# A change to a kernel

A Trainium2 kernel in raw Bass. Each change is traced through the code before it is run; then its result is given, and at the end why.

## The inputs

From the reference program:

~~~python
kernel_name = 'mk_cond_seq_d4_seqx_r8_fd9f0c'
~~~

The reference program's inputs, by name, type and shape:

~~~text
x: float32 [32, 32, 128]
condB_theta: float32 [32]
condB_phi: float32 [32]
itok_B_34_63: int32 [32]
fside_Bx16xSxS_0: float32 [32, 16, 32, 32]
itok_B_0_15: int32 [32]
condB_gatescore: float32 [32]
mask_Bx1xSxS_bk0: bool [32, 1, 32, 32]
L1_cond_W_ada: float32 [128, 256]
L1_cond_b_ada: float32 [256]
L1_cond_Wq: float32 [128, 128]
L1_cond_bq: float32 [128]
L1_cond_Wk: float32 [128, 128]
L1_cond_bk: float32 [128]
L1_cond_Wv: float32 [128, 128]
L1_cond_bv: float32 [128]
L1_cond_Wo: float32 [128, 128]
L1_cond_bo: float32 [128]
L1_cond_W1: float32 [128, 512]
L1_cond_b1: float32 [512]
L1_cond_W2: float32 [512, 128]
L1_cond_b2: float32 [128]
L1_cond_g2: float32 [128]
L1_cond_beta2: float32 [128]
L2_cond_down_W: float32 [32, 128]
L2_cond_down_b: float32 [32]
L2_cond_up_W: float32 [128, 32]
L2_cond_up_b: float32 [128]
L2_cond_expert_W: float32 [16, 32, 32]
L2_cond_expert_b: float32 [16, 32]
L2_cond_domain_emb: float32 [16, 32]
L2_cond_ln_gamma: float32 [128]
L2_cond_ln_beta: float32 [128]
L3_cond_Wq: float32 [128, 128]
L3_cond_bq: float32 [128]
L3_cond_Wk: float32 [128, 128]
L3_cond_bk: float32 [128]
L3_cond_Wv: float32 [128, 128]
L3_cond_bv: float32 [128]
L3_cond_Wo: float32 [128, 128]
L3_cond_bo: float32 [128]
L3_cond_W1: float32 [128, 512]
L3_cond_b1: float32 [512]
L3_cond_W2: float32 [512, 128]
L3_cond_b2: float32 [128]
L3_cond_gamma1: float32 [128]
L3_cond_beta1: float32 [128]
L3_cond_gamma2: float32 [128]
L3_cond_beta2: float32 [128]
~~~

## The kernel

This version passes the check below. Parts that the changes do not touch are left out, as marked.

~~~python
from contextlib import ExitStack
import numpy as np
import concourse.bass as bass
from concourse import mybir
F32 = mybir.dt.float32
BF16 = mybir.dt.bfloat16
I32 = mybir.dt.int32
U8 = mybir.dt.uint8
ALU = mybir.AluOpType
ACT = mybir.ActivationFunctionType
AX = mybir.AxisListType
B, S, D, F, H = 32, 32, 128, 512, 16
DH = D // H
P = 128
CHUNKS = 4
HB = B // CHUNKS
TOK = HB * S
TILES = TOK // P
TB = P // S
G = D // 32
J = 32 // DH
FC = F // P
A, E = 32, 16
EPS = 1e-5
MASKED = -1e30
MAGIC = 12582912.0
TWO_PI_HI = 6.28125
TWO_PI_LO = 2 * np.pi - TWO_PI_HI
PI_BELOW = 3.1415925
NSTAT = 6
LAYER_STEPS = ["transposes_in", "features_in", "project_qk", "residual_in", "spread_k", "copy_q", "scores",
               "softmax", "subtract", "project_v", "exps", "spread_v", "transpose_probs", "context",
               "recip", "normalise", "attn_out", "middle", "rstd_mid", "norm_mid", "residual_mid", "transposes_mid",
               "features_mid", "ffn_in", "gelu", "ffn_out", "after_ffn"]
ADAPTER_STEPS = ["adapter_transposes", "adapter_residual", "adapter_features", "adapter_down",
                 "adapter_gelu", "adapter_expert", "adapter_bias", "adapter_up", "adapter_out",
                 "adapter_rstd", "adapter_norm", "rstd_in3", "norm_in3"]
STEPS = [(name, 1) for name in ["rotate", "rstd_in1", "modulate", "scale_mask"] + LAYER_STEPS] \
    + [(name, 2) for name in ADAPTER_STEPS] + [(name, 3) for name in LAYER_STEPS]
TURNS = (
# ... lines 41 to 44 left out
COLS = {}
# ... lines 46 to 50 left out
NCOLS = sum(w for _, w in COLS.values())
ROWS = ["ada_scale", "ada_shift", "bo1", "b21", "up_b", "ln_g", "ln_b", "bo3", "b23"]
CONSTS = {}
# ... lines 54 to 58 left out
NCONSTS = sum(w for _, w in CONSTS.values())
# ... lines 60 to 62 left out
    def put(name, value):
        at, width = CONSTS[name]
        c[:, at:at + width] = value
# ... lines 66 to 78 left out
def cond_seq(nc, x, fside, mask, cols, rows, consts, w_ada, w1, w3, experts, up_wT, scalars, steps,
             domains, out):
    with ExitStack() as ctx:
        def sb(name, shape, dt=F32):
            return ctx.enter_context(nc.sbuf_tensor(name, shape, dt))
        def sem(name):
            return ctx.enter_context(nc.semaphore(name))
# ... lines 86 to 96 left out
        def col(name):
            at, width = COLS[name]
            return cols_sb[:, at:at + width]
        def row(name):
            return rows_sb[:, ROWS.index(name), :]
        def const(name, rows_=P):
            at, width = CONSTS[name]
            return const_sb[0:rows_, at:at + width]
        ident = const("ident")
        wq, wk, wv, wo, wf1, wf2 = ({} for _ in range(6))
        for layer in (1, 3):
# ... lines 108 to 117 left out
        emb = sb("emb", [P, P])
        ada_seq = sb("ada_seq", [P, 2 * D])
        of_token = sb("of_token", [P, B, S])
        hot = sb("hot", [E + 1, 6, B])
        wselT = sb("wselT", [A, B, A])
        ebias = sb("ebias", [A, B])
        bo_all = sb("bo_all", [P, 2, D])
        half_pow = sb("half_pow", [P, TILES])
        mask_b = sb("mask_b", [P, B, S], BF16)
        ident_b = sb("ident_b", [P, P], BF16)
        causal_b = sb("causal_b", [P, S], BF16)
        def each(name, shape, dt=F32):
            return [sb(f"{name}_{c}", shape, dt) for c in range(CHUNKS)]
        xin = each("xin", [P, TILES, D])
        xrot = each("xrot", [P, TILES, D])
        res = each("res", [P, TILES, D])
        res_b = each("res_b", [P, TILES, D])
        mid = each("mid", [P, TILES, D])
        mid_b = each("mid_b", [P, TILES, D])
        post = each("post", [P, TILES, D])
        post_b = each("post_b", [P, TILES, D])
        norm = each("norm", [P, TILES, D])
        stats = each("stats", [P, TILES, NSTAT])
        mv = each("mv", [P, TILES, 2])
        rstd = each("rstd", [P, TILES])
        feat = each("feat", [P, TOK])
        qT = each("qT", [P, TOK])
        ks = each("ks", [P, J, HB, S])
        vs = each("vs", [P, HB, J, 32])
        bias = sb("bias", [P, B, J, S])
        sc = each("sc", [P, HB, J, S])
        peak = each("peak", [P, HB, J])
        pt = each("pt", [P, HB, J, S])
        rsum = each("rsum", [P, TOK])
        ctxT = each("ctxT", [P, TOK])
        act = [k[:, :, :, :].rearrange("p j b s -> p (j b s)").rearrange("p (c n) -> p c n", c=FC) for k in ks]
        hid = [t[0:A, :] for t in ctxT]
        hid2 = [t[0:A, :] for t in rsum]
        ps = [ctx.enter_context(nc.psum_tensor(f"ps_{c}", [P, 4 * TOK], F32)) for c in range(CHUNKS)]
        def slot(c, i, width=TOK):
            return ps[c][:, i * TOK:i * TOK + width]
        def slot_tiles(c, i):
            return slot(c, i).rearrange("p (t n) -> p t n", t=TILES)
        (consts_in, cols_in, ada_rows_in, rows_in, wada_in, small_in, steps_in, up_in, expert_in,
         mask_in, out_done) = (
            sem(n) for n in ("consts_in", "cols_in", "ada_rows_in", "rows_in", "wada_in", "small_in",
                             "steps_in", "up_in", "expert_in", "mask_in", "out_done"))
        w_in = {1: sem("w1_in"), 3: sem("w3_in")}
        x_in = [sem("x_in_0"), sem("x_in_rest")]
        bias_in = [sem(f"bias_in_{c}") for c in range(CHUNKS)]
        (pool_setup, angles_set, sin_set, rot_spread, rot_set, emb_angle, emb_silu, emb_set,
         dve_steps, hot_set, sel_made, sel_set, bo_made, bo_set, small_set, seq_made) = (
            sem(n) for n in ("pool_setup", "angles_set", "sin_set", "rot_spread", "rot_set", "emb_angle",
                             "emb_silu", "emb_set", "dve_steps", "hot_set", "sel_made",
                             "sel_set", "bo_made", "bo_set", "small_set", "seq_made"))
        def per_chunk(name):
            return [sem(f"{name}_{c}") for c in range(CHUNKS)]
        (mask_scaled, ada_made, modulated, transposed, feat_ready, stats_done, scale_made, normed, projected,
         k_spread, q_copied, v_spread, scored, softmax_steps, subtracted, exped, prob_T, ctx_made,
         recip_made, ctx_ready, tokens_made, mid_ready, res_b_ready, mid_b_ready, ffn1_made, ffn_act, post_ready,
         adapter_made, down_act, adapter_steps) = (
            per_chunk(n) for n in ("mask_scaled", "ada_made", "modulated", "transposed", "feat_ready", "stats_done",
                                   "scale_made", "normed", "projected", "k_spread", "q_copied", "v_spread", "scored",
                                   "softmax_steps", "subtracted", "exped", "prob_T", "ctx_made", "recip_made",
                                   "ctx_ready", "tokens_made", "mid_ready", "res_b_ready", "mid_b_ready",
                                   "ffn1_made", "ffn_act", "post_ready", "adapter_made", "down_act",
                                   "adapter_steps"))
        def upto(layer, count, each_layer):
            return (layer // 2) * each_layer + count
        TRANSPOSE = {"in1": 1, "mid1": 2, "adapter": 3, "in3": 4, "mid3": 5}
        PRODUCT = {"attn1": 1, "ffn1": 2, "up": 3, "attn3": 4, "ffn3": 5}
        NORM = {"in1": 0, "mid1": 1, "adapter": 2, "in3": 3, "mid3": 4}
        NORMED = {"mid1": 1, "in3": 2, "mid3": 3}
        MIDDLE = {"mid1": 1, "adapter": 2, "mid3": 3}
        STAT_STEPS = 2 * TILES
        SCALE_STEPS = 2
        def rows_of(tensor, c, b0=0, b1=HB):
            return tensor[c][:, b0:b1].rearrange("p b j s -> p (b j) s")
        def score_rows(c, b0=0, b1=HB):
            return ps[c][:, b0 * P:b1 * P].rearrange("p (n s) -> p n s", s=S)
        def peaks(c, b0=0, b1=HB):
            return peak[c][:, b0:b1, :].rearrange("p b j -> p (b j)").unsqueeze(2)\
                .to_broadcast([P, (b1 - b0) * J, S])
        LAST = CHUNKS - 1
        experts_ps, ebias_ps = ps[LAST][0:A, 0:A * B], ps[LAST][A:2 * A, 0:B]
        seq_ps = slot(2, 0)
        rot_ps, bo1_ps, bo3_ps = slot(1, 2, B // TB * 9), slot(1, 3, D), slot(0, 1, D)
        BANK = HB // 2
        SOFTMAX_STEPS = {1: 5, 3: 4}
        def run_steps(parts):
            done = [0] * CHUNKS
            for c in map(int, TURNS):
                name, layer = STEPS[done[c]]
                done[c] += 1
                if name in parts:
                    parts[name](layer, c)
        block = ctx.enter_context(nc.Block())
        @block.sync
        def _(sp):
            sp.dma_start(scalar_sb[:, :, :], scalars).then_inc(small_in, 16)
            sp.dma_start(const_sb[:, :], consts).then_inc(consts_in, 16)
# ... lines 219 to 222 left out
            sp.dma_start(cols_sb[:, :], cols).then_inc(cols_in, 16)
            sp.dma_start(w_sb[1][:, :], w1).then_inc(w_in[1], 16)
            sp.dma_start(rows_sb[:, 2:, :], rows[2:, :].partition_broadcast(P)).then_inc(rows_in, 16)
            for c in range(1, CHUNKS):
                sp.dma_start(xin[c][:, :, :], x[:, c * TILES:(c + 1) * TILES, :]).then_inc(x_in[1], 16)
            for g in range(G):
                sp.dma_start(mask_u8[g * S:(g + 1) * S, :, :], mask).then_inc(mask_in, 16)
            for c in range(CHUNKS):
                b0, b1 = c * HB, (c + 1) * HB
                sp.dma_start(bias[:, b0:b1], fside[:, b0:b1]).then_inc(bias_in[c], 16)
            sp.dma_start(w_sb[3][:, :], w3).then_inc(w_in[3], 16)
            for c in range(CHUNKS):
                sp.wait_ge(post_ready[c], 2 + TILES)
                dst = out.rearrange("(u b) s d -> (b s) u d", b=TB)[:, c * TILES:(c + 1) * TILES, :]
                sp.dma_start(dst, post[c][:, :, :]).then_inc(out_done, 16)
            sp.wait_ge(out_done, 16 * CHUNKS)
        @block.gpsimd
        def _(pool):
            pool.memset(half_pow[:, :], -0.5).then_inc(pool_setup, 1)
            pool.memset(emb[:, B:P], 0.0).then_inc(pool_setup, 1)
            pool.wait_ge(consts_in, 16)
            pool.tensor_copy(of_token[:, :, :],
                             ident[:, 0:B].unsqueeze(2).to_broadcast([P, B, S])).then_inc(pool_setup, 1)
            def norm_scale(which, c):
                pool.wait_ge(stats_done[c], (NORM[which] + 1) * STAT_STEPS)
                pool.tensor_scalar(rstd[c][:, :], mv[c][:, :, 1], EPS, 1.0, ALU.add, ALU.mult).then_inc(scale_made[c], 1)
                pool.wait_ge(scale_made[c], SCALE_STEPS * NORM[which] + 1)
                pool.tensor_tensor(rstd[c][:, :], rstd[c][:, :], half_pow[:, :], ALU.pow).then_inc(scale_made[c], 1)
            def scale_mask(c):
                b0, b1 = c * HB, (c + 1) * HB
                pool.wait_ge(mask_in, 16 * G)
                pool.memset(vs[c][:, :, :, :], 0.0).then_inc(mask_scaled[c], 1)
                pool.tensor_scalar(mask_b[:, b0:b1, :], mask_u8[:, b0:b1, :], MASKED, None,
                                   ALU.mult).then_inc(mask_scaled[c], 1)
            def add_row(dst, src, what):
                return pool.tensor_tensor(dst, src, what.unsqueeze(1).to_broadcast([P, TILES, D]), ALU.add)
            def residual_in(layer, c):
                pool.wait_ge(bo_set, layer // 2 + 1)
                if layer == 1:
                    pool.wait_ge(modulated[c], 4 + 2 * TILES)
                else:
                    pool.wait_ge(adapter_steps[c], 1 + 2 * TILES)
                add_row(res_b[c][:, :, :], res[c][:, :, :], bo_all[:, layer // 2, :]).then_inc(res_b_ready[c], 1)
            def residual_mid(layer, c):
                pool.wait_ge(mid_ready[c], MIDDLE[f"mid{layer}"])
                pool.wait_ge(rows_in, 16)
                add_row(mid_b[c][:, :, :], mid[c][:, :, :], row(f"b2{layer}")).then_inc(mid_b_ready[c], 1)
                if layer == 3:
                    t0 = c * TILES
                    gate = rot[:, t0:t0 + TILES, 8:9].to_broadcast([P, TILES, D])
                    for n, (what, op) in enumerate([(res[c][:, :, :], ALU.subtract), (gate, ALU.mult),
                                                    (res[c][:, :, :], ALU.add)]):
                        pool.wait_ge(mid_b_ready[c], upto(3, n + 1, 1))
                        pool.tensor_tensor(mid_b[c][:, :, :], mid_b[c][:, :, :], what,
                                           op).then_inc(mid_b_ready[c], 1)
            def subtract(layer, c):
                if layer == 1:
                    pool.wait_ge(softmax_steps[c], 4)
                    pool.tensor_tensor(rows_of(sc, c, BANK), rows_of(sc, c, BANK), peaks(c, BANK),
                                       ALU.subtract).then_inc(subtracted[c], 1)
            def adapter_residual(c):
                pool.wait_ge(post_ready[c], 1)
                add_row(post_b[c][:, :, :], post[c][:, :, :], row("up_b")).then_inc(post_ready[c], 1)
            run_steps({
                "rstd_in1": lambda layer, c: norm_scale("in1", c), "scale_mask": lambda layer, c: scale_mask(c),
                "residual_in": residual_in, "subtract": subtract,
                "rstd_mid": lambda layer, c: norm_scale(f"mid{layer}", c), "residual_mid": residual_mid,
                "adapter_residual": lambda layer, c: adapter_residual(c),
                "adapter_rstd": lambda layer, c: norm_scale("adapter", c),
                "rstd_in3": lambda layer, c: norm_scale("in3", c)})
        @block.scalar
        def _(sca):
# ... lines 295 to 304 left out
            sca.dma_start(expert_sb[E:E + 1, 0:A * A].rearrange("p (o a) -> p o a", o=A),
                          consts[0:A, at:at + A].unsqueeze(0)).then_inc(expert_in, 16)
            sca.dma_start(up_sb[:, :], up_wT).then_inc(up_in, 16)
            tables = ["silu"]
            def log_exp_tables():
                if tables[0] != "log_exp":
                    sca.preload_act_table_set("natural_log_exp_and_others")
                    tables[0] = "log_exp"
            log_exp_tables()
            def take_experts():
                sca.wait_ge(sel_made, 1)
                sca.copy(wselT[:, :, :].rearrange("a b o -> a o b"),
                         experts_ps.rearrange("a (o b) -> a o b", b=B)).then_inc(sel_set, 1)
                sca.copy(ebias[:, :], ebias_ps).then_inc(sel_set, 1)
            def features(which, c, at_slot, affine=None):
                sca.wait_ge(transposed[c], TRANSPOSE[which])
                sca.wait_ge(cols_in, 16)
                if affine:
                    ins = sca.activation(feat[c][:, :], slot(c, at_slot), ACT.Identity, scale=col(affine[0]),
                                         bias=col(affine[1]))
                else:
                    ins = sca.activation(feat[c][:, :], slot(c, at_slot), ACT.Copy)
                ins.then_inc(feat_ready[c], 1)
            def features_in(layer, c):
                features(f"in{layer}", c, 3, ("gin3", "bin3") if layer == 3 else None)
            def features_mid(layer, c):
                features(f"mid{layer}", c, 0, (f"g{layer}", f"beta{layer}"))
            def copy_q(layer, c):
                sca.wait_ge(cols_in, 16)
                sca.wait_ge(projected[c], upto(layer, 2, 3))
                sca.activation(qT[c][:, :], slot(c, 0), ACT.Identity, bias=col(f"bq{layer}")).then_inc(q_copied[c], 1)
            def spread_v(layer, c):
                sca.wait_ge(projected[c], upto(layer, 3, 3))
                sca.wait_ge(mask_scaled[c], 1)
                for g in range(G):
                    src = slot(c, 1)[g * 32:(g + 1) * 32, :].rearrange("p (n d) -> p n d", d=DH)
                    dst = vs[c][g * 32:(g + 1) * 32].rearrange("p b j f -> p (b j) f")
                    sca.copy(dst[:, :, g * DH:(g + 1) * DH], src).then_inc(v_spread[c], 1)
            def exps(layer, c):
                sca.wait_ge(softmax_steps[c], upto(layer, SOFTMAX_STEPS[layer], SOFTMAX_STEPS[1]))
                if layer == 1:
                    sca.wait_ge(subtracted[c], 1)
                log_exp_tables()
                sca.activation(rows_of(sc, c), rows_of(sc, c), ACT.Exp).then_inc(exped[c], 1)
            def recip(layer, c):
                sca.wait_ge(ctx_made[c], upto(layer, 1, 2))
                log_exp_tables()
                sca.activation(rsum[c][:, :], slot(c, 2), ACT.Ln).then_inc(recip_made[c], 1)
                sca.wait_ge(recip_made[c], upto(layer, 1, 2))
                sca.activation(rsum[c][:, :], rsum[c][:, :], ACT.Exp, scale=-1.0).then_inc(recip_made[c], 1)
            def gelu(layer, c):
                func = ACT.Gelu_apprx_sigmoid if layer == 1 else ACT.Gelu
                tables[0] = "gelu"
                for i in range(FC):
                    sca.wait_ge(ffn1_made[c], upto(layer, 2 * (i // 2) + 2, FC))
                    sca.activation(act[c][:, i, :], slot(c, i), func,
                                   bias=col(f"b1{layer}")[:, i:i + 1]).then_inc(ffn_act[c], 1)
            def adapter_gelu(c):
                sca.wait_ge(adapter_made[c], 1)
                tables[0] = "gelu"
                sca.activation(hid[c], slot(c, 0)[0:A, :], ACT.Gelu,
                               bias=col("down_b")[0:A, :]).then_inc(down_act[c], 1)
            run_steps({
                "rotate": lambda layer, c: take_experts() if c == LAST else None,
                "features_in": features_in, "copy_q": copy_q, "spread_v": spread_v, "exps": exps, "recip": recip,
                "features_mid": features_mid, "gelu": gelu,
                "adapter_features": lambda layer, c: features("adapter", c, 3),
                "adapter_gelu": lambda layer, c: adapter_gelu(c)})
        @block.tensor
        def _(pe):
            def transpose_tiles(src, c, at_slot, tile_ready=None):
                for t in range(TILES):
                    if tile_ready:
                        pe.wait_ge(tile_ready[0], tile_ready[1] + t)
                    last = pe.transpose(slot(c, at_slot)[:, t * P:(t + 1) * P], src[c][:, t, :], ident)
                last.then_inc(transposed[c], 1)
            pe.wait_ge(consts_in, 16)
            pe.wait_ge(sin_set, 1)
            pe.matmul(rot_ps, const("to_tokens", TB),
                      rot4[:, :, :].rearrange("p t c -> p (t c)"), start=True, stop=True).then_inc(rot_spread, 1)
            def choose_experts():
                pe.wait_ge(expert_in, 48)
                pe.wait_ge(hot_set, 1)
                for o in range(A):
                    pe.matmul(experts_ps[:, o * B:(o + 1) * B], expert_sb[:, o * A:(o + 1) * A],
                              hot[:, 5, :], start=True, stop=True)
                pe.matmul(ebias_ps, expert_sb[0:E, A * A:A * A + A], hot[0:E, 5, :], start=True,
                          stop=False)
                pe.matmul(ebias_ps, expert_sb[0:E, A * A + A:A * A + 2 * A], hot[0:E, 1, :],
                          start=False, stop=True).then_inc(sel_made, 1)
            pe.wait_ge(wada_in, 16)
# ... lines 396 to 398 left out
            def bv_out(layer, where):
                pe.wait_ge(w_in[layer], 16)
                pe.matmul(where, col(f"bv{layer}").to_broadcast([P, P]), wo[layer], start=True,
                          stop=True).then_inc(bo_made, 1)
            def ada(c):
# ... lines 404 to 416 left out
            def transposes_in(layer, c):
                if layer == 1:
                    if c == 1:
                        pe.wait_ge(bo_set, 1)
                    transpose_tiles(res, c, 3, (modulated[c], 4 + TILES + 1))
                else:
                    transpose_tiles(norm, c, 3, (normed[c], (NORMED["in3"] - 1) * TILES + 1))
            def project_qk(layer, c):
                pe.wait_ge(feat_ready[c], TRANSPOSE[f"in{layer}"])
                for i, w in ((2, wk[layer]), (0, wq[layer])):
                    pe.matmul(slot(c, i), w, feat[c][:, :], start=True, stop=True).then_inc(projected[c], 1)
            def project_v(layer, c):
                pe.wait_ge(softmax_steps[c], 2 if layer == 1 else upto(3, SOFTMAX_STEPS[3], SOFTMAX_STEPS[1]))
                for b in range(HB):
                    for g in range(G):
                        last = pe.matmul(slot(c, 1)[g * 32:(g + 1) * 32, b * 32:(b + 1) * 32],
                                         feat[c][:, b * S:(b + 1) * S], wv[layer][:, g * 32:(g + 1) * 32],
                                         start=True, stop=True)
                last.then_inc(projected[c], 1)
            def scores(layer, c):
# ... lines 437 to 441 left out
                for b0 in range(0, HB, BANK):
                    if layer == 1:
                        at = c * HB + b0
                        masks = mask_b[:, at:at + BANK, :].unsqueeze(2).to_broadcast([P, BANK, J, S])
                    else:
                        masks = causal_b[:, :].unsqueeze(1).to_broadcast([P, BANK * J, S])
                    pe.matmul(ps[c][:, b0 * P:(b0 + BANK) * P], ident_b[:, :], masks, start=True, stop=False)
                    for b in range(b0, b0 + BANK):
# ... lines 450 to 454 left out
            def context(layer, c):
                pe.wait_ge(prob_T[c], upto(layer, 1, 1))
                pe.wait_ge(v_spread[c], upto(layer, J, J))
                for j in range(J):
                    last = pe.matmul(slot(c, 2)[32 * j:32 * j + 32, :], const("ones_diag"), pt[c][:, :, j, :],
                                     start=True, stop=True)
                last.then_inc(ctx_made[c], 1)
                for b in range(HB):
                    for j in range(J):
                        last = pe.matmul(slot(c, 0)[32 * j:32 * j + 32, b * S:(b + 1) * S],
                                         vs[c][:, b, j, :], pt[c][:, b, j, :], start=True, stop=True)
                last.then_inc(ctx_made[c], 1)
            def attn_out(layer, c):
                pe.wait_ge(ctx_ready[c], upto(layer, 1, 1))
                for t in range(TILES):
                    last = pe.matmul(slot(c, 3)[:, t * D:(t + 1) * D], ctxT[c][:, t * P:(t + 1) * P], wo[layer],
                                     start=True, stop=True)
                last.then_inc(tokens_made[c], 1)
            def transposes_mid(layer, c):
                transpose_tiles(norm, c, 0, (normed[c], (NORMED[f"mid{layer}"] - 1) * TILES + 1))
            def ffn_in(layer, c):
                pe.wait_ge(feat_ready[c], TRANSPOSE[f"mid{layer}"])
                for i in range(FC):
                    pe.matmul(slot(c, i), wf1[layer][:, i * P:(i + 1) * P], feat[c][:, :], start=True,
                              stop=True).then_inc(ffn1_made[c], 1)
            def ffn_out(layer, c):
                for t in range(TILES):
                    for i in range(FC):
                        if t == 0:
                            pe.wait_ge(ffn_act[c], upto(layer, max(i + 1, 2), FC))
                        last = pe.matmul(slot(c, 0)[:, t * D:(t + 1) * D], act[c][:, i, t * P:(t + 1) * P],
                                         wf2[layer][:, i, :], start=(i == 0), stop=(i == FC - 1))
                last.then_inc(tokens_made[c], 1)
            def adapter_transposes(c):
                pe.wait_ge(post_ready[c], 1)
                transpose_tiles(post, c, 3)
                if c == 0:
                    bv_out(3, bo3_ps)
            def adapter_down(c):
                pe.wait_ge(feat_ready[c], TRANSPOSE["adapter"])
                pe.matmul(slot(c, 0)[0:A, :], col("down_wT"), feat[c][:, :], start=True, stop=True)\
                    .then_inc(adapter_made[c], 1)
            def adapter_expert(c):
                pe.wait_ge(down_act[c], 1)
                for b in range(HB):
                    last = pe.matmul(slot(c, 2)[0:A, b * S:(b + 1) * S], wselT[:, c * HB + b, :],
                                     hid[c][:, b * S:(b + 1) * S], start=True, stop=True)
                last.then_inc(adapter_made[c], 1)
            def adapter_up(c):
                pe.wait_ge(adapter_steps[c], 1)
                pe.wait_ge(up_in, 16)
                for t in range(TILES):
                    last = pe.matmul(slot(c, 0)[:, t * D:(t + 1) * D], hid2[c][:, t * P:(t + 1) * P], up_sb[:, :],
                                     start=True, stop=True)
                last.then_inc(tokens_made[c], 1)
            run_steps({
                "rotate": lambda layer, c: choose_experts() if c == LAST else None,
                "rstd_in1": lambda layer, c: ada(c), "transposes_in": transposes_in, "project_qk": project_qk,
                "scores": scores, "project_v": project_v, "context": context,
                "attn_out": attn_out, "transposes_mid": transposes_mid, "ffn_in": ffn_in, "ffn_out": ffn_out,
                "adapter_transposes": lambda layer, c: adapter_transposes(c),
                "adapter_down": lambda layer, c: adapter_down(c),
                "adapter_expert": lambda layer, c: adapter_expert(c),
                "adapter_up": lambda layer, c: adapter_up(c)})
        @block.vector
        def _(dve):
            linked = [0]
            def link(ins):
                linked[0] += 1
                ins.then_inc(dve_steps, 1)
                dve.wait_ge(dve_steps, linked[0])
            def reduce_angle(a, t, turns, phase):
                link(dve.tensor_scalar(t, a, 1 / (2 * np.pi), turns, ALU.mult, ALU.add))
                link(dve.tensor_scalar(t, t, MAGIC, None, ALU.add))
                link(dve.tensor_scalar(t, t, -MAGIC, None, ALU.add))
                link(dve.scalar_tensor_tensor(a, t, -TWO_PI_HI, a, ALU.mult, ALU.add))
                link(dve.scalar_tensor_tensor(a, t, -float(TWO_PI_LO), a, ALU.mult, ALU.add))
                link(dve.tensor_scalar(a, a, phase, PI_BELOW, ALU.add, ALU.min))
                return dve.tensor_scalar(a, a, -PI_BELOW, None, ALU.max)
            dve.wait_ge(small_in, 16)
            link(dve.tensor_copy(rot4[:, :, 8], scalar_sb[:, 2, :]))
            for which in range(2):
                src = scalar_sb[:, which, :]
                for i in (0, 1):
                    dve.tensor_scalar(angle[:, :, 2 * which + i], src, float(np.pi / 2), None, ALU.add)
                dve.tensor_copy(angle[:, :, 4 + 2 * which], src)
                last = dve.tensor_scalar(angle[:, :, 5 + 2 * which], src, -1.0, None, ALU.mult)
            link(last)
            reduce_angle(angle[:, :, :], turn[:, :, :], 0.0, 0.0).then_inc(angles_set, 1)
            dve.wait_ge(consts_in, 16)
            dve.wait_ge(steps_in, 16)
            link(dve.tensor_copy(emb_t[:, :], steps_sb[:, :]))
            link(dve.tensor_scalar(emb_e[:, :], emb_t[:, :], 40.0, const("freq"), ALU.mult, ALU.mult))
            reduce_angle(emb_e[:, :], emb_t[:, :], const("turns"), const("phase")).then_inc(emb_angle, 1)
            dve.wait_ge(rot_spread, 1)
            dve.tensor_copy(rot[:, :, :].rearrange("p t c -> p (t c)"), rot_ps).then_inc(rot_set, 1)
            def one_hot_domains():
                dve.wait_ge(expert_in, 48)
                link(dve.tensor_copy(hot[:, 0, :], domain_sb[:, :]))
                link(dve.tensor_scalar(hot[:, 2, :], hot[:, 0, :], 0.0, float(E - 1), ALU.max, ALU.min))
                dve.tensor_tensor(hot[:, 3, :], hot[:, 0, :], hot[:, 2, :], ALU.is_equal)
                link(dve.tensor_scalar(hot[:, 1, :], hot[:, 2, :], const("expert_no", E + 1), None, ALU.is_equal))
                link(dve.scalar_tensor_tensor(hot[:, 4, :], hot[:, 1, :], const("row_e", E + 1), hot[:, 3, :],
                                              ALU.subtract, ALU.mult))
                dve.tensor_scalar(hot[:, 5, :], hot[:, 4, :], const("row_e", E + 1), None,
                                  ALU.add).then_inc(hot_set, 1)
            def small_operands():
                dve.tensor_copy(causal_b[:, :], const("causal"))
                dve.tensor_copy(ident_b[:, :], ident).then_inc(small_set, 1)
            def norm_stats(which, c, src, tile_ready=None):
                n = NORM[which] * STAT_STEPS
                for t in range(TILES):
                    if tile_ready:
                        dve.wait_ge(tile_ready[0], tile_ready[1] + t)
                    dve.bn_stats(stats[c][:, t, :], src[c][:, t, :]).then_inc(stats_done[c], 1)
                for t in range(TILES):
                    dve.wait_ge(stats_done[c], n + t + 1)
                    dve.bn_aggr(mv[c][:, t, :], stats[c][:, t, :]).then_inc(stats_done[c], 1)
            def norm_apply(which, c, src):
                dve.wait_ge(scale_made[c], SCALE_STEPS * (NORM[which] + 1))
                for t in range(TILES):
                    dve.scalar_tensor_tensor(norm[c][:, t, :], src[c][:, t, :], mv[c][:, t, 0:1],
                                             rstd[c][:, t:t + 1].to_broadcast([P, D]), ALU.subtract,
                                             ALU.mult).then_inc(normed[c], 1)
            def rotate(c):
                dve.wait_ge(x_in[min(c, 1)], 16 if c == 0 else 16 * (CHUNKS - 1))
                dve.wait_ge(rot_set, 1)
                t0 = c * TILES
                x4 = xin[c][:, :, :].rearrange("p t (i f) -> p t i f", f=4)
                x5 = xin[c][:, :, :].rearrange("p t (i a f) -> p t i a f", a=2, f=2)
                sin_part = norm[c][:, :, :].rearrange("p t (i a f) -> p t i a f", a=2, f=2)
                s4 = rot[:, t0:t0 + TILES, 4:8].rearrange("p t (a f) -> p t a f", f=2)
                for i in range(2):
                    dve.tensor_tensor(sin_part[:, :, :, :, i], x5[:, :, :, :, 1 - i],
                                      s4[:, :, :, i].unsqueeze(2).to_broadcast([P, TILES, D // 4, 2]),
                                      ALU.mult).then_inc(modulated[c], 1)
                dve.tensor_tensor(xrot[c][:, :, :].rearrange("p t (i f) -> p t i f", f=4), x4,
                                  rot[:, t0:t0 + TILES, 0:4].unsqueeze(2).to_broadcast([P, TILES, D // 4, 4]),
                                  ALU.mult).then_inc(modulated[c], 1)
                if c == 0:
                    dve.wait_ge(ada_rows_in, 16)
                    link(dve.tensor_scalar(row("ada_scale"), row("ada_scale"), 1.0, None, ALU.add))
                    dve.wait_ge(seq_made, 1)
                    dve.tensor_tensor(ada_seq[:, :], seq_ps, rows_sb[:, 0:2, :].rearrange("p r n -> p (r n)"),
                                      ALU.add).then_inc(emb_set, 1)
                dve.wait_ge(modulated[c], 3)
                dve.tensor_tensor(xrot[c][:, :, :], xrot[c][:, :, :], norm[c][:, :, :],
                                  ALU.add).then_inc(modulated[c], 1)
                dve.wait_ge(modulated[c], 4)
                norm_stats("in1", c, xrot)
                if c == 0:
                    small_operands()
            def modulate(c):
                dve.wait_ge(ada_made[c], 1)
                dve.wait_ge(scale_made[c], SCALE_STEPS * (NORM["in1"] + 1))
                ada = ps[c][:, 0:2 * TOK].rearrange("p (t r n) -> p t r n", t=TILES, r=2)
                for t in range(TILES):
                    dve.scalar_tensor_tensor(norm[c][:, t, :], xrot[c][:, t, :], mv[c][:, t, 0:1],
                                             ada[:, t, 0, :], ALU.subtract, ALU.mult).then_inc(modulated[c], 1)
                for t in range(TILES):
                    dve.wait_ge(modulated[c], 4 + t + 1)
                    dve.scalar_tensor_tensor(res[c][:, t, :], norm[c][:, t, :], rstd[c][:, t:t + 1],
                                             ada[:, t, 1, :], ALU.mult, ALU.add).then_inc(modulated[c], 1)
                if c == 0:
                    dve.wait_ge(bo_made, 1)
                    dve.wait_ge(rows_in, 16)
                    dve.tensor_tensor(bo_all[:, 0, :], bo1_ps, row("bo1"), ALU.add).then_inc(bo_set, 1)
            def spread_k(layer, c):
                dve.wait_ge(projected[c], upto(layer, 1, 3))
                dve.wait_ge(cols_in, 16)
                dve.scalar_tensor_tensor(ks[c][:, :, :, :].rearrange("p j b s -> p j (b s)"),
                                         slot(c, 2).unsqueeze(1).to_broadcast([P, J, TOK]), col(f"bk{layer}"),
                                         const("kspread").unsqueeze(2).to_broadcast([P, J, TOK]), ALU.add,
                                         ALU.mult).then_inc(k_spread[c], 1)
                if layer == 1 and c == 0:
                    one_hot_domains()
            def softmax(layer, c):
                banks = [(0, BANK), (BANK, HB)]
                src = [score_rows(c, *bank) for bank in banks]
                dst = [rows_of(sc, c, *bank) for bank in banks]
                if layer == 1:
                    dve.wait_ge(bias_in[c], 16)
                    for i, (b0, b1) in enumerate(banks):
                        dve.wait_ge(scored[c], i + 1)
                        dve.tensor_tensor(dst[i], src[i],
                                          bias[:, c * HB + b0:c * HB + b1].rearrange("p b j s -> p (b j) s"),
                                          ALU.add).then_inc(softmax_steps[c], 1)
                for i, (b0, b1) in enumerate(banks):
# ... lines 643 to 645 left out
                        dve.wait_ge(scored[c], upto(3, i + 1, 2))
                    dve.tensor_reduce(peak[c][:, b0:b1, :].rearrange("p b j -> p (b j)"),
                                      dst[i] if layer == 1 else src[i], AX.X, ALU.max).then_inc(softmax_steps[c], 1)
                if layer == 1:
                    dve.wait_ge(softmax_steps[c], 3)
                    dve.tensor_tensor(dst[0], dst[0], peaks(c, *banks[0]), ALU.subtract).then_inc(softmax_steps[c], 1)
                else:
                    for i, bank in enumerate(banks):
                        dve.wait_ge(softmax_steps[c], upto(3, i + 1, SOFTMAX_STEPS[1]))
                        dve.tensor_tensor(dst[i], src[i], peaks(c, *bank), ALU.subtract).then_inc(softmax_steps[c], 1)
            def transpose_probs(layer, c):
                dve.wait_ge(exped[c], upto(layer, 1, 1))
                dve.transpose(pt[c][:, :, :, :].rearrange("p b j s -> p (b j s)"),
                              sc[c][:, :, :, :].rearrange("p b j s -> p (b j s)")).then_inc(prob_T[c], 1)
            def normalise(layer, c):
                dve.wait_ge(ctx_made[c], upto(layer, 2, 2))
                dve.wait_ge(recip_made[c], upto(layer, 2, 2))
                dve.tensor_tensor(ctxT[c][:, :], slot(c, 0), rsum[c][:, :], ALU.mult).then_inc(ctx_ready[c], 1)
            def middle(layer, c):
                dve.wait_ge(tokens_made[c], PRODUCT[f"attn{layer}"])
                dve.wait_ge(res_b_ready[c], upto(layer, 1, 1))
                dve.tensor_tensor(mid[c][:, :, :], slot_tiles(c, 3), res_b[c][:, :, :],
                                  ALU.add).then_inc(mid_ready[c], 1)
                dve.wait_ge(mid_ready[c], MIDDLE[f"mid{layer}"])
                norm_stats(f"mid{layer}", c, mid)
            def norm_mid(layer, c):
                norm_apply(f"mid{layer}", c, mid)
            def after_ffn(layer, c):
                dve.wait_ge(tokens_made[c], PRODUCT[f"ffn{layer}"])
                if layer == 1:
                    dve.wait_ge(mid_b_ready[c], 1)
                    dve.tensor_tensor(post[c][:, :, :], slot_tiles(c, 0), mid_b[c][:, :, :],
                                      ALU.add).then_inc(post_ready[c], 1)
                else:
                    dve.wait_ge(mid_b_ready[c], upto(3, 4, 1))
                    for t in range(TILES):
                        dve.scalar_tensor_tensor(post[c][:, t, :], slot_tiles(c, 0)[:, t, :],
                                                 rot[:, c * TILES + t, 8:9], mid_b[c][:, t, :], ALU.mult,
                                                 ALU.add).then_inc(post_ready[c], 1)
            def adapter_bias(c):
                dve.wait_ge(adapter_made[c], 2)
                if c == 0:
                    dve.wait_ge(bo_made, 2)
                    dve.tensor_tensor(bo_all[:, 1, :], bo3_ps, row("bo3"), ALU.add).then_inc(bo_set, 1)
                dve.tensor_tensor(hid2[c].rearrange("a (b s) -> a b s", b=HB),
                                  slot(c, 2)[0:A, :].rearrange("a (b s) -> a b s", b=HB),
                                  ebias[:, c * HB:(c + 1) * HB].unsqueeze(2).to_broadcast([A, HB, S]),
                                  ALU.add).then_inc(adapter_steps[c], 1)
            def adapter_out(c):
                dve.wait_ge(tokens_made[c], PRODUCT["up"])
                dve.wait_ge(post_ready[c], 2)
                dve.tensor_tensor(mid[c][:, :, :], slot_tiles(c, 0), post_b[c][:, :, :],
                                  ALU.add).then_inc(mid_ready[c], 1)
                dve.wait_ge(mid_ready[c], MIDDLE["adapter"])
                norm_stats("adapter", c, mid)
            def adapter_norm(c):
                dve.wait_ge(scale_made[c], SCALE_STEPS * (NORM["adapter"] + 1))
                for t in range(TILES):
                    dve.scalar_tensor_tensor(norm[c][:, t, :], mid[c][:, t, :], mv[c][:, t, 0:1], row("ln_g"),
                                             ALU.subtract, ALU.mult).then_inc(adapter_steps[c], 1)
                for t in range(TILES):
                    dve.wait_ge(adapter_steps[c], 1 + t + 1)
                    dve.scalar_tensor_tensor(res[c][:, t, :], norm[c][:, t, :], rstd[c][:, t:t + 1],
                                             row("ln_b"), ALU.mult, ALU.add).then_inc(adapter_steps[c], 1)
                norm_stats("in3", c, res, (adapter_steps[c], 1 + TILES + 1))
            def norm_in3(c):
                norm_apply("in3", c, res)
            run_steps({
                "rotate": lambda layer, c: rotate(c), "modulate": lambda layer, c: modulate(c),
                "spread_k": spread_k, "softmax": softmax, "transpose_probs": transpose_probs,
                "normalise": normalise, "middle": middle, "norm_mid": norm_mid, "after_ffn": after_ffn,
                "adapter_bias": lambda layer, c: adapter_bias(c), "adapter_out": lambda layer, c: adapter_out(c),
                "adapter_norm": lambda layer, c: adapter_norm(c), "norm_in3": lambda layer, c: norm_in3(c)})
def kernel(**inputs):
    import concourse.bacc as bacc
    from concourse.bass_utils import run_bass_kernel_spmd as run
    a = {name: np.asarray(value) for name, value in inputs.items()}
    def layer(prefix):
        heads_swapped = a[prefix + "Wo"].reshape(G, J, DH, D).transpose(1, 0, 2, 3).reshape(D, D)
        parts = [a[prefix + n] for n in ("Wq", "Wk", "Wv")] + [heads_swapped, a[prefix + "W1"]]
        w2 = a[prefix + "W2"].reshape(FC, P, D).transpose(1, 0, 2).reshape(P, FC * D)
        return np.concatenate(parts + [w2], axis=1)
    def column(name):
        v = a[name].reshape(-1, P if a[name].size >= P else a[name].size)
        if name.endswith("bv"):
            v = v.reshape(G, J, DH).transpose(1, 0, 2).reshape(1, D)
        return np.pad(v, ((0, 0), (0, P - v.shape[1]))).T
    l1, l2, l3 = "L1_cond_", "L2_cond_", "L3_cond_"
    column_names = [l1 + n for n in ("bq", "bk", "bv", "g2", "beta2", "b1")] + \
        [l3 + n for n in ("bq", "bk", "bv", "gamma1", "beta1", "gamma2", "beta2", "b1")] + [l2 + "down_b"]
    row_names = [l1 + "b_ada", l1 + "bo", l1 + "b2", l2 + "up_b", l2 + "ln_gamma", l2 + "ln_beta",
                 l3 + "bo", l3 + "b2"]
    per_tile = (B // TB, TB)
    arrays = {
        "x": a["x"].reshape(B // TB, P, D).transpose(1, 0, 2),
        "fside": a["fside_Bx16xSxS_0"].reshape(B, G, J, S, S).transpose(1, 3, 0, 2, 4).reshape(P, B, J, S),
        "mask": a["mask_Bx1xSxS_bk0"].reshape(B, S, S).transpose(1, 0, 2),
        "cols": np.concatenate([column(n) for n in column_names] + [a[l2 + "down_W"].T], axis=1),
        "rows": np.concatenate([a[n] for n in row_names]).reshape(len(ROWS), D),
        "consts": shape_constants(),
        "w_ada": a[l1 + "W_ada"],
        "w1": layer(l1),
        "w3": layer(l3),
        "experts": np.concatenate([a[l2 + "expert_W"].reshape(E, A * A), a[l2 + "expert_b"],
                                   a[l2 + "domain_emb"]], axis=1),
        "up_wT": a[l2 + "up_W"].T,
        "scalars": np.stack([a[n].reshape(per_tile).T for n in ("condB_theta", "condB_phi", "condB_gatescore")],
                            axis=1),
        "steps": a["itok_B_34_63"],
        "domains": a["itok_B_0_15"],
    }
    arrays = {name: np.ascontiguousarray(v) for name, v in arrays.items()}
    nc = bacc.Bacc("TRN2", target_bir_lowering=False, num_devices=1)
    args = [nc.dram_tensor(f"in_{name}", v.shape, mybir.dt.from_np(v.dtype), kind="ExternalInput").ap()
            for name, v in arrays.items()]
    out = nc.dram_tensor("out", (B, S, D), F32, kind="ExternalOutput").ap()
    cond_seq(nc, *args, out)
    r = run(nc, [{f"in_{name}": v for name, v in arrays.items()}], core_ids=[0])
    return r.results[0]["out"]
~~~

## The check

Each version is built for the chip and then run in the instruction-level simulator with its race detector on. The run must end, and the outputs must be finite and agree with the reference within bounds. A version can fail by a data race, a semaphore race, a deadlock, NaN or inf, wrong values, a read of memory that it has not written, or a refusal by the build. The simulator fills memory that was never written with NaN and refuses most reads of bytes that still belong to an earlier tile.

## Change 1, to the kernel above

~~~diff
--- before.py
+++ after.py
@@ -140,6 +140,7 @@
         stats = each("stats", [P, TILES, NSTAT])
         mv = each("mv", [P, TILES, 2])
         rstd = each("rstd", [P, TILES])
+        shift = each("shift", [P, TILES])
         feat = each("feat", [P, TOK])
         qT = each("qT", [P, TOK])
         ks = each("ks", [P, J, HB, S])
@@ -190,7 +191,7 @@
         NORMED = {"mid1": 1, "in3": 2, "mid3": 3}
         MIDDLE = {"mid1": 1, "adapter": 2, "mid3": 3}
         STAT_STEPS = 2 * TILES
-        SCALE_STEPS = 2
+        SCALE_STEPS = 2 + TILES
         def rows_of(tensor, c, b0=0, b1=HB):
             return tensor[c][:, b0:b1].rearrange("p b j s -> p (b j) s")
         def score_rows(c, b0=0, b1=HB):
@@ -245,9 +246,14 @@
                              ident[:, 0:B].unsqueeze(2).to_broadcast([P, B, S])).then_inc(pool_setup, 1)
             def norm_scale(which, c):
                 pool.wait_ge(stats_done[c], (NORM[which] + 1) * STAT_STEPS)
+                n = SCALE_STEPS * NORM[which]
                 pool.tensor_scalar(rstd[c][:, :], mv[c][:, :, 1], EPS, 1.0, ALU.add, ALU.mult).then_inc(scale_made[c], 1)
-                pool.wait_ge(scale_made[c], SCALE_STEPS * NORM[which] + 1)
+                pool.wait_ge(scale_made[c], n + 1)
                 pool.tensor_tensor(rstd[c][:, :], rstd[c][:, :], half_pow[:, :], ALU.pow).then_inc(scale_made[c], 1)
+                pool.wait_ge(scale_made[c], n + 2)
+                for t in range(TILES):
+                    pool.tensor_scalar(shift[c][:, t:t + 1], mv[c][:, t, 0:1], rstd[c][:, t:t + 1], -1.0, ALU.mult,
+                                       ALU.mult).then_inc(scale_made[c], 1)
             def scale_mask(c):
                 b0, b1 = c * HB, (c + 1) * HB
                 pool.wait_ge(mask_in, 16 * G)
@@ -327,6 +333,15 @@
                 ins.then_inc(feat_ready[c], 1)
             def features_in(layer, c):
                 features(f"in{layer}", c, 3, ("gin3", "bin3") if layer == 3 else None)
+            def norm_apply(which, c, src):
+                for t in range(TILES):
+                    sca.wait_ge(scale_made[c], SCALE_STEPS * NORM[which] + 2 + t + 1)
+                    sca.activation(norm[c][:, t, :], src[c][:, t, :], ACT.Identity, scale=rstd[c][:, t:t + 1],
+                                   bias=shift[c][:, t:t + 1]).then_inc(normed[c], 1)
+            def norm_mid(layer, c):
+                norm_apply(f"mid{layer}", c, mid)
+            def norm_in3(c):
+                norm_apply("in3", c, res)
             def features_mid(layer, c):
                 features(f"mid{layer}", c, 0, (f"g{layer}", f"beta{layer}"))
             def copy_q(layer, c):
@@ -367,7 +382,7 @@
             run_steps({
                 "rotate": lambda layer, c: take_experts() if c == LAST else None,
                 "features_in": features_in, "copy_q": copy_q, "spread_v": spread_v, "exps": exps, "recip": recip,
-                "features_mid": features_mid, "gelu": gelu,
+                "norm_mid": norm_mid, "norm_in3": lambda layer, c: norm_in3(c), "features_mid": features_mid, "gelu": gelu,
                 "adapter_features": lambda layer, c: features("adapter", c, 3),
                 "adapter_gelu": lambda layer, c: adapter_gelu(c)})
         @block.tensor
@@ -570,12 +585,6 @@
                 for t in range(TILES):
                     dve.wait_ge(stats_done[c], n + t + 1)
                     dve.bn_aggr(mv[c][:, t, :], stats[c][:, t, :]).then_inc(stats_done[c], 1)
-            def norm_apply(which, c, src):
-                dve.wait_ge(scale_made[c], SCALE_STEPS * (NORM[which] + 1))
-                for t in range(TILES):
-                    dve.scalar_tensor_tensor(norm[c][:, t, :], src[c][:, t, :], mv[c][:, t, 0:1],
-                                             rstd[c][:, t:t + 1].to_broadcast([P, D]), ALU.subtract,
-                                             ALU.mult).then_inc(normed[c], 1)
             def rotate(c):
                 dve.wait_ge(x_in[min(c, 1)], 16 if c == 0 else 16 * (CHUNKS - 1))
                 dve.wait_ge(rot_set, 1)
@@ -606,7 +615,7 @@
                     small_operands()
             def modulate(c):
                 dve.wait_ge(ada_made[c], 1)
-                dve.wait_ge(scale_made[c], SCALE_STEPS * (NORM["in1"] + 1))
+                dve.wait_ge(scale_made[c], SCALE_STEPS * NORM["in1"] + 2)
                 ada = ps[c][:, 0:2 * TOK].rearrange("p (t r n) -> p t r n", t=TILES, r=2)
                 for t in range(TILES):
                     dve.scalar_tensor_tensor(norm[c][:, t, :], xrot[c][:, t, :], mv[c][:, t, 0:1],
@@ -668,8 +677,6 @@
                                   ALU.add).then_inc(mid_ready[c], 1)
                 dve.wait_ge(mid_ready[c], MIDDLE[f"mid{layer}"])
                 norm_stats(f"mid{layer}", c, mid)
-            def norm_mid(layer, c):
-                norm_apply(f"mid{layer}", c, mid)
             def after_ffn(layer, c):
                 dve.wait_ge(tokens_made[c], PRODUCT[f"ffn{layer}"])
                 if layer == 1:
@@ -699,7 +706,7 @@
                 dve.wait_ge(mid_ready[c], MIDDLE["adapter"])
                 norm_stats("adapter", c, mid)
             def adapter_norm(c):
-                dve.wait_ge(scale_made[c], SCALE_STEPS * (NORM["adapter"] + 1))
+                dve.wait_ge(scale_made[c], SCALE_STEPS * NORM["adapter"] + 2)
                 for t in range(TILES):
                     dve.scalar_tensor_tensor(norm[c][:, t, :], mid[c][:, t, :], mv[c][:, t, 0:1], row("ln_g"),
                                              ALU.subtract, ALU.mult).then_inc(adapter_steps[c], 1)
@@ -708,14 +715,12 @@
                     dve.scalar_tensor_tensor(res[c][:, t, :], norm[c][:, t, :], rstd[c][:, t:t + 1],
                                              row("ln_b"), ALU.mult, ALU.add).then_inc(adapter_steps[c], 1)
                 norm_stats("in3", c, res, (adapter_steps[c], 1 + TILES + 1))
-            def norm_in3(c):
-                norm_apply("in3", c, res)
             run_steps({
                 "rotate": lambda layer, c: rotate(c), "modulate": lambda layer, c: modulate(c),
                 "spread_k": spread_k, "softmax": softmax, "transpose_probs": transpose_probs,
-                "normalise": normalise, "middle": middle, "norm_mid": norm_mid, "after_ffn": after_ffn,
+                "normalise": normalise, "middle": middle, "after_ffn": after_ffn,
                 "adapter_bias": lambda layer, c: adapter_bias(c), "adapter_out": lambda layer, c: adapter_out(c),
-                "adapter_norm": lambda layer, c: adapter_norm(c), "norm_in3": lambda layer, c: norm_in3(c)})
+                "adapter_norm": lambda layer, c: adapter_norm(c)})
 def kernel(**inputs):
     import concourse.bacc as bacc
     from concourse.bass_utils import run_bass_kernel_spmd as run
~~~

### Trace

1. The hunks in order.
- New SBUF buffers `shift_0..3`, each `[P, TILES]` fp32.
- `SCALE_STEPS` changes from 2 to `2 + TILES`. `TOK` = 8·32 = 256 and `TILES` = 2, so the value is 4.
- Pool `norm_scale`: a third wait, then two `tensor_scalar` ops that read `mv` and `rstd`, write `shift` and increment `scale_made`.
- ScalarE gains `norm_apply`, `norm_mid` and `norm_in3`, writing `norm[c]` and incrementing `normed[c]`.
- ScalarE's step table gains the two names.
- VectorE loses `norm_apply` with its wait on `scale_made`.
- `modulate` waits for `SCALE_STEPS * NORM["in1"] + 2`.
- VectorE loses `norm_mid`.
- `adapter_norm` waits for `SCALE_STEPS * NORM["adapter"] + 2`.
- VectorE loses `norm_in3` and both table entries.

2. Arithmetic and counts. The old result was `(src - mean) * rstd`. The new one is `Identity(rstd * src + shift)` with `shift = mean * rstd * -1.0`, which is the same value up to rounding. Per norm, `scale_made[c]` rises by four: add, pow, shift 0, shift 1. The norms sit at in1 0..4, mid1 4..8, adapter 8..12, in3 12..16 and mid3 16..20. ScalarE waits `SCALE_STEPS * NORM[which] + 2 + t + 1`: for mid1, 7 then 8; for in3, 15 then 16; for mid3, 19 then 20. Each equals the value after the matching shift. Only Pool increments this semaphore, on one queue, so no other increment can meet these waits.

3. Does Pool read its own results too early? `pool.wait_ge(scale_made[c], n + 2)` stands between the pow that writes `rstd` and the first shift. For in1 that is 2, and for mid3 it is 18. Both match. `mv` was finished under `stats_done`, waited at the head of `norm_scale`. `shift` is therefore written from finished bytes, and ScalarE reads column `t` only after that column's increment.

4. Operands. The Pool op has `[P, 1]` in, `[P, 1]` out, a pointer scalar and an fp32 immediate, all in SBUF. The Trainium skill says a Pool instruction may not touch PSUM, and none of these does. The ScalarE op takes `scale` and `bias` as per-partition `[P, 1]` pointers, a form the skill describes for ACTIVATE; `features` already uses `ACT.Identity` with two such columns. Four `[128, 2]` fp32 buffers are a small growth.

5. Step order on ScalarE. In `STEPS`, `norm_mid` follows `rstd_mid` and precedes `transposes_mid` and `features_mid`; `norm_in3` follows `rstd_in3` and precedes layer 3's `transposes_in`. Every compute engine walks the same `TURNS`. The ScalarE wait thus depends on Pool and VectorE work placed earlier in that common order, and no cycle appears. `normed` still gets `TILES` increments per norm: PE waits `(NORMED["mid1"] - 1) * TILES + 1 + t` = 1, 2; in3 gives 3, 4; mid3 gives 5, 6.

6. `norm[c]` now has writers on two engines. For mid1, VectorE's `modulate` reads `norm` to make `res`; the PE transposes, attention, `mid` and the statistics follow before `scale_made` reaches 7. For the adapter, VectorE writes `norm` after mid1's PE transposes, `feat`, the FFN and the adapter product. For in3, ScalarE waits 15, which needs in3's statistics on `res`. Those come after the ops that read `norm`, with `adapter_steps` waits of `1 + TILES + 1` = 4 and 5. These orders close.

7. Sources `mid` and `res`. ScalarE reads `mid` in mid1; the next write is VectorE's `adapter_out`, which waits `tokens_made` = 3, downstream of `normed` through PE and the FFN. `res` is read by ScalarE for in3 after `bn_stats` has read the same finished tiles. Their later readers only read. Closed by `dve.wait_ge(tokens_made[c], PRODUCT["up"])`.

8. Overwriting `rstd` and `shift`. Pool rewrites both for the next norm after a `stats_done` wait. For mid1 to adapter, that count lies downstream of `normed` through FFN and adapter. For in3 to mid3, it lies downstream through layer 3's attention. For adapter to in3, ScalarE did not read the adapter's values, and VectorE read `rstd` before the in3 statistics. These close for the reads by ScalarE and VectorE.

9. Overwriting `mv`. Formerly VectorE waited for the last `scale_made` of a norm, after which Pool no longer touched `mv`. Now Pool reads `mv[c][:, t, 0:1]` after count n + 2, and two VectorE waiters stop exactly at n + 2. Does anything hold VectorE's next `bn_aggr` behind the shifts?
- in1: `modulate` proceeds at 2, shifts at 3 and 4 may be open. The next `mv` write is mid1's `bn_aggr` in `middle`, after `dve.wait_ge(res_b_ready[c], upto(layer, 1, 1))`. That increment belongs to Pool's `residual_in`, later on the same queue. The skill says GpSimd is FIFO per Q7 and an instruction completes only when all eight cores have, so its increment covers the shifts. Closed.
- mid1: the next `mv` write is the adapter's, downstream of ScalarE's wait for 7 and 8. Closed.
- in3: mid3's `bn_aggr` follows ScalarE's wait for 15 and 16 through `normed`. Closed.
- adapter: continued below.

10. The adapter in detail, any chunk `c`. Pool: add gives 9, wait for 9, pow gives 10, wait for 10, then shift 0 reads `mv[c][:, 0, 0:1]` (11), shift 1 reads `mv[c][:, 1, 0:1]` (12). VectorE: `dve.wait_ge(scale_made[c], SCALE_STEPS * NORM["adapter"] + 2)` releases at 10. It then writes `norm` for both tiles, waits `adapter_steps` 2 and 3, writes `res`, and calls `norm_stats("in3", c, res, ...)` inside the same function. That waits `adapter_steps` 4 and 5 for `bn_stats`, then `stats_done` at 13 and 14, and issues `dve.bn_aggr(mv[c][:, t, :], ...)`.

11. Could one of those waits involve Pool? `adapter_steps` values 2..5 come from VectorE itself (1 comes from `adapter_bias`), and `stats_done` comes from VectorE only. No other step runs between, since this is one call of `adapter_norm`. So after count 10 nothing carries Pool's progress to VectorE. Conversely, Pool's shifts wait only for 10. Pool's read of `mv[c][:, t, 0:1]` and VectorE's write of the same bytes are unordered, for both tiles. In time the shifts probably finish first, but that is no ordering. The adapter's `shift` is never consumed, so the value lost would not show in the output.

12. The left-out lines (`TURNS`, parts of ada, scores, softmax and the constants) do not enter this pair: the accesses and all waits between them are printed.

13. Weighing: counts, shapes, deadlock and the in1 case hold. The fault found is the write-after-read on `mv[c]` between Pool's adapter shifts and VectorE's in3 `bn_aggr`, caused by shortening the adapter wait to n + 2. No semaphore is ambiguous, and values would likely be right. The forecast is that the race detector reports a data race on `mv`.

Verdict before the run: it fails with a data race (chance of passing: 6 in 100).

### Result

The version failed with a data race.

~~~text
RaceCondition: Single-core race (core 0)
WRITE(mv_0) without proper synchronization with prior op READ(mv_0) which is Pool instruction #65, but this WRITE is only synchronized with Pool instructions through #64.
Prior Instruction I-197 :  PL TensorScalarPtr wait:S[scale_made_0]>=10 out=[dt.float32@shift_0_set:[[2, 128], [1, 1]]] in=[dt.float32@mv_0_set:[[4, 128], [1, 1]], dt.float32@rstd_0_set:[[2, 128], [1, 1]], -1] op0=AluOpType.mult reverse0=False op1=AluOpType.mult reverse1=False apply_transpose=False is_tensor_scalar_addr=False is_scalar_tensor_tensor=False is_tensor_tensor_scan=False negate_second_output=False  update:S[scale_made_0]++1
Current Instruction I-2214 : DVE BNStatsAggregate wait:S[stats_done_0]>=13 out=[dt.float32@mv_0_set:[[4, 128], [1, 2]]] in=[dt.float32@stats_0_set:[[12, 128], [1, 6]]]  update:S[stats_done_0]++1
~~~

## Trying a fix

Steps 9 to 11 found this fault. Pool #65, the prior instruction I-197, waits `scale_made_0` >= 10 and reads `mv_0`; I-2214 is the in3 `bn_aggr` at `stats_done_0` >= 13. VectorE's shortened wait covers Pool only through #64, so `adapter_norm` must wait for 12.

~~~diff
--- before.py
+++ after.py
@@ -707,5 +707,5 @@
                 norm_stats("adapter", c, mid)
             def adapter_norm(c):
-                dve.wait_ge(scale_made[c], SCALE_STEPS * NORM["adapter"] + 2)
+                dve.wait_ge(scale_made[c], SCALE_STEPS * (NORM["adapter"] + 1))
                 for t in range(TILES):
                     dve.scalar_tensor_tensor(norm[c][:, t, :], mid[c][:, t, :], mv[c][:, t, 0:1], row("ln_g"),
~~~

`SCALE_STEPS * (NORM["adapter"] + 1)` is 12, reached only after both adapter shifts, so the in3 `bn_aggr` follows both reads of `mv`. The shifts wait only for 10, so no cycle arises. The similar wait in `modulate` stays: `res_b_ready` comes later on Pool's queue and guards mid1's `bn_aggr`. The remaining risk is a later fault in the in3 or mid3 path hidden by this stop; its printed waits close. Chance of passing: 91 in 100.

The patched version passed the check.

The pass confirms that the wait for 12 cures the fault in the simulator; the patched version was not run on a chip. The try's "`adapter_norm` must wait for 12" is too strong: by the code, dropping the unused adapter shifts and recounting the later `scale_made` waits would also do. The wait orders more than needed: `norm` and `res` need only 10, so their overlap with the shifts is given up; it could stand just before `norm_stats("in3", ...)`. ScalarE's norms stay.

## Why change 1 failed

The rule, from the message and the code: a write needs a wait that covers the earlier read on another engine. Before the change Pool's last reader of `mv` preceded the pow, and the full count 2·3 = 6 covered it.

On a chip the order is equally missing, but the adapter's `shift` is never read, and Pool rewrites it for in3. By the code the output is unharmed (not run).

The trace in hindsight. The cause was reached; steps 10 and 11 decided it, and their numbers recount. Step 11's "probably finish first" is a guess about time that the result does not settle. The message names only tile 0 of chunk 0; the trace's "for both tiles" follows from the code. Step 10's "any chunk" and step 12's setting aside of `TURNS` go too far: that left-out order decides whether, in another chunk, VectorE has already waited on a Pool step queued after the shifts before it enters `adapter_norm`, and the message settles chunk 0 only. The patched version keeps the in1 shifts and the wait for 2 in `modulate`, so its pass supports step 9's closing of in1 through `res_b_ready` in the simulator. The same pass supports steps 4 to 7, as the shifts and ScalarE's norms are unchanged there.

To carry over. When a new reader is appended behind a semaphore count and other engines' waits are set to the earlier count, check for each such waiter whether the next write of the bytes read, by it or by an engine that it releases, is held behind the new reader, even where the new result is unused.
